# Adapter B matrices fetched per sample by DMA and split on chip, scaling moved into the rank mask, and the high halves of x moved to the scalar engine

A Trainium2 kernel in raw Bass, reviewed for correctness before it was run.

## The reference

~~~python
import numpy as np
import jax
import jax.numpy as jnp
def _softmax(x, axis=-1):
    return jax.nn.softmax(x, axis=axis)
def _gelu(x):
    return jax.nn.gelu(x, approximate=True)
def _silu(x):
    return jax.nn.silu(x)
def _sigmoid(x):
    return jax.nn.sigmoid(x)
def _layernorm(x, axis=-1, eps=1e-05):
    m = jnp.mean(x, axis=axis, keepdims=True)
    v = jnp.var(x, axis=axis, keepdims=True)
    return (x - m) / jnp.sqrt(v + eps)
def _scatter_add(tgt, idx, src, axis=0):
    return tgt.at[idx].add(src)
def _segment_sum(src, seg, n):
    return jax.ops.segment_sum(src, seg, n)
kernel_name = 'mk_cond_resid_d2_seqx_r4_1a746b'
def setup_inputs(seed: int=0):
    np.random.seed(seed)
    _w = jnp.asarray
    def _rec_inputs():
        import jax
        import jax.numpy as jnp
        _rk = jax.random.key(seed)
        x = -7.109e-05 + 0.9999 * jax.random.normal(jax.random.fold_in(_rk, 1), (32, 64, 512), jnp.float32)
        _lenS = 64 - jax.random.randint(jax.random.fold_in(_rk, 7), (32,), 0, max(1, 64 // 4) + 1, jnp.int32)
        _lenS2 = 64 - jax.random.randint(jax.random.fold_in(_rk, 8), (32,), 0, max(1, 64 // 4) + 1, jnp.int32)
        itok_B_1_198 = jax.random.randint(jax.random.fold_in(_rk, 11), (32,), 1, 199, jnp.int32)
        itok_B_0_6 = jax.random.randint(jax.random.fold_in(_rk, 12), (32,), 0, 7, jnp.int32)
        return (x, itok_B_1_198, itok_B_0_6)
    x, itok_B_1_198, itok_B_0_6 = _rec_inputs()
    def _L0_cond_setup():
        import jax, jax.numpy as jnp
        import numpy as np
        B, C, T = (128, 64, 512)
        S, D = (200, 64)
        key = jax.random.key(seed)
        k1, k2, k3 = jax.random.split(key, 3)
        x = jax.random.normal(k1, (B, C, T), dtype=jnp.float32)
        conditions = jax.random.randint(k2, (B,), 0, S, dtype=jnp.int64)
        weights = jax.random.normal(k3, (S, C, D), dtype=jnp.float32) / jnp.sqrt(jnp.float32(C))
        return {'x': x, 'conditions': conditions, 'weights': weights}
    _L0_cond_all = _L0_cond_setup()
    _L0_cond_in = {k: v for k, v in _L0_cond_all.items() if k in ('weights',)}
    del _L0_cond_all
    def _L1_cond_setup():
        import jax, jax.numpy as jnp
        import numpy as np
        B, T, D_IN, D_OUT = (16, 512, 512, 512)
        N_ADAPTERS, RANK = (8, 16)
        key = jax.random.key(seed)
        k_x, k_w, k_a, k_b, k_s, k_idx = jax.random.split(key, 6)
        x = jax.random.normal(k_x, (B, T, D_IN), dtype=jnp.float32)
        W = jax.random.normal(k_w, (D_OUT, D_IN), dtype=jnp.float32) * (1.0 / np.sqrt(D_IN))
        A = jax.random.normal(k_a, (N_ADAPTERS, RANK, D_IN), dtype=jnp.float32) * 0.02
        Bm = jax.random.normal(k_b, (N_ADAPTERS, D_OUT, RANK), dtype=jnp.float32) * 0.02
        scalings = jnp.ones((N_ADAPTERS,), dtype=jnp.float32)
        adapter_idx = jax.random.randint(k_idx, (B,), 0, N_ADAPTERS, dtype=jnp.int32)
        return {'x': x, 'W': W, 'A': A, 'Bm': Bm, 'scalings': scalings, 'adapter_idx': adapter_idx}
    _L1_cond_all = _L1_cond_setup()
    _L1_cond_in = {k: v for k, v in _L1_cond_all.items() if k in ('W', 'A', 'Bm', 'scalings')}
    del _L1_cond_all
    return {'x': x, 'itok_B_1_198': itok_B_1_198, 'itok_B_0_6': itok_B_0_6, 'L0_cond_weights': _L0_cond_in['weights'], 'L1_cond_W': _L1_cond_in['W'], 'L1_cond_A': _L1_cond_in['A'], 'L1_cond_Bm': _L1_cond_in['Bm'], 'L1_cond_scalings': _L1_cond_in['scalings']}
def reference(x, itok_B_1_198, itok_B_0_6, L0_cond_weights, L1_cond_W, L1_cond_A, L1_cond_Bm, L1_cond_scalings):
    import jax
    import jax.numpy as jnp
    def _L0_cond_ref(x, conditions, weights):
        import jax, jax.numpy as jnp
        import numpy as np
        B, C, T = (128, 64, 512)
        S, D = (200, 64)
        w = weights[conditions]
        return jnp.einsum('bct,bcd->bdt', x, w)
    def _L1_cond_ref(x, W, A, Bm, scalings, adapter_idx):
        import jax, jax.numpy as jnp
        import numpy as np
        B, T, D_IN, D_OUT = (16, 512, 512, 512)
        N_ADAPTERS, RANK = (8, 16)
        H = jnp.einsum('btd,od->bto', x, W)
        A_b = A[adapter_idx]
        B_b = Bm[adapter_idx]
        s_b = scalings[adapter_idx]
        xa = jnp.einsum('btd,brd->btr', x, A_b)
        delta = jnp.einsum('btr,bor->bto', xa, B_b)
        delta = jax.lax.stop_gradient(delta * s_b[:, None, None])
        return H + delta
    x = x + _L0_cond_ref(x, itok_B_1_198, L0_cond_weights)
    x = x + _L1_cond_ref(x, L1_cond_W, L1_cond_A, L1_cond_Bm, L1_cond_scalings, itok_B_0_6)
    return x
_drawn_inputs = setup_inputs
def setup_inputs(seed=0):
    import zlib
    import numpy as np
    out = dict(_drawn_inputs(seed))
    spreads = {'L1_cond_scalings': (1.0, 0.2)}
    factors = {}
    for name, (base, spread) in spreads.items():
        noise = np.random.default_rng([zlib.crc32(name.encode()), seed]).standard_normal(out[name].shape)
        drawn = base * np.exp(spread * noise) if base else spread * noise
        out[name] = jnp.asarray(drawn.astype(out[name].dtype))
    for name, factor in factors.items():
        out[name] = (out[name] * factor).astype(out[name].dtype)
    return out
~~~

## The kernel before

This version passed the check below.

~~~python
from contextlib import ExitStack
import concourse.bass as bass
from concourse import mybir
def adapted_residual_kernel(nc, xt, indices, w0, w_t, a_t, b_t, scales, out):
    fp32 = mybir.dt.float32
    fp32r = mybir.dt.float32r
    int32 = mybir.dt.int32
    ALU = mybir.AluOpType
    ACT = mybir.ActivationFunctionType
    ds = bass.ds
    TILES, P, WIDTH = xt.shape
    C = w0.shape[1]
    PER = P // C
    K = WIDTH // P
    RANK, ADAPTERS, OUT = b_t.shape
    AC = PER * RANK
    ROW = AC + OUT + AC
    HALF = (OUT + AC) // 2
    BANK = 512
    GROUPS = 4
    XBUFS = 3
    WARM_UP = 9
    READ = 2
    AHEAD = 6
    FIRST = (AC, 0)
    A_BANK = (1, 0)
    A_AT = BANK - HALF
    Z_PARTS = (((BANK - HALF, 0, HALF), (0, HALF, OUT - HALF)),
               ((BANK - HALF + AC, 0, HALF - AC), (0, HALF - AC, HALF)))
    BANK_AT = (BANK - HALF, 0)
    HH, HL, LH = 0, 1, 2
    PRODUCTS = [(n, k) for n in (HH, LH, HL) for k in range(K)]
    BATCHES = ((0, 1), (1, 2)) + tuple((t, t + 2) for t in range(2, TILES, 2))
    BATCH_OF = [next(i for i, (a, b) in enumerate(BATCHES) if a <= t < b) for t in range(TILES)]
    ctx = ExitStack()
    with ctx:
        def sb(name, shape, dt):
            return ctx.enter_context(nc.sbuf_tensor(name, shape, dt))
        def ps(name, shape):
            return ctx.enter_context(nc.psum_tensor(name, shape, fp32))
        def sem(name):
            return ctx.enter_context(nc.semaphore(name))
        index_sb = sb("index_sb", [1, 2, TILES * PER], int32)
        ident = sb("ident", [P, P], fp32)
        ident_r = sb("ident_r", [P, P], fp32r)
        own_rank = sb("own_rank", [P, AC], fp32)
        warm = sb("warm", [1, 2], fp32)
        w_raw = sb("w_raw", [P, K, OUT], fp32)
        moving = sb("moving", [P, 2, K, ROW], fp32r)
        a_raw = sb("a_raw", [P, ADAPTERS, K * RANK], fp32)
        a_table = sb("a_table", [P, ADAPTERS, 2, K * RANK], fp32r)
        scale_sb = sb("scale_sb", [P, 1], fp32)
        b_raw = sb("b_raw", [P, OUT], fp32)
        b_split = sb("b_split", [P, 2, OUT], fp32r)
        b_table = sb("b_table", [C, ADAPTERS, OUT], fp32)
        b_stack = sb("b_stack", [P, 2, OUT], fp32r)
        x_raw = sb("x_raw", [P, TILES, WIDTH], fp32)
        x_high = sb("x_high", [P, XBUFS, WIDTH], fp32r)
        x_low = sb("x_low", [P, XBUFS, WIDTH], fp32r)
        w0_sb = sb("w0_sb", [P, TILES, P], fp32)
        w0_high = sb("w0_high", [P, TILES, P], fp32r)
        w0_low = sb("w0_low", [P, TILES, P], fp32r)
        low_rank = sb("low_rank", [P, AC], fp32)
        low_rank_parts = sb("low_rank_parts", [P, PER, 2, 2, RANK], fp32r)
        low_rank_t = sb("low_rank_t", [P, 2, P], fp32r)
        z_high = sb("z_high", [P, 2, OUT], fp32r)
        z_low = sb("z_low", [P, 2, OUT], fp32r)
        out_sb = sb("out_sb", [P, TILES, OUT], fp32)
        z_ps = [ps(f"z_ps{i}", [P, 2, BANK]) for i in range(2)]
        out_ps = [ps(f"out_ps{i}", [P, OUT]) for i in range(2)]
        turned_ps = [ps(f"turned_ps{i}", [P, BANK]) for i in range(2)]
        index_loaded = sem("index_loaded")
        x_loaded = [sem(f"x_loaded{t}") for t in range(TILES)]
        w_loaded = [sem(f"w_loaded{k}") for k in range(K)]
        a_loaded = sem("a_loaded")
        b_loaded = sem("b_loaded")
        w0_loaded = [sem(f"w0_loaded{i}") for i in range(len(BATCHES))]
        b_table_loaded = sem("b_table_loaded")
        ident_step = sem("ident_step")
        ident_ready = sem("ident_ready")
        ident_r_ready = sem("ident_r_ready")
        own_rank_ready = sem("own_rank_ready")
        warm_ready = sem("warm_ready")
        w0_cleared = sem("w0_cleared")
        w_diag = sem("w_diag")
        w_high_ready = sem("w_high_ready")
        w_low_ready = sem("w_low_ready")
        a_high_ready = sem("a_high_ready")
        a_ready = sem("a_ready")
        a_cols_ready = sem("a_cols_ready")
        b_high_ready = sem("b_high_ready")
        b_low_ready = sem("b_low_ready")
        b_stack_ready = sem("b_stack_ready")
        x_high_ready = sem("x_high_ready")
        x_low_ready = sem("x_low_ready")
        w0_added = sem("w0_added")
        w0_high_ready = sem("w0_high_ready")
        w0_low_ready = sem("w0_low_ready")
        low_rank_done = sem("low_rank_done")
        low_rank_masked = sem("low_rank_masked")
        parts_high_ready = sem("parts_high_ready")
        parts_ready = sem("parts_ready")
        turned = sem("turned")
        low_rank_ready = sem("low_rank_ready")
        z_done = sem("z_done")
        z_high_ready = sem("z_high_ready")
        z_low_ready = sem("z_low_ready")
        out_done = sem("out_done")
        out_ready = sem("out_ready")
        last_ready = sem("last_ready")
        stored = sem("stored")
        block = ctx.enter_context(nc.Block())
        def read_indices(eng, kind, t, count, tiles):
            _, values = nc.values_load_multi_w_load_instructions(
                index_sb[0:1, kind, PER * t:PER * (t + tiles)], engines=(eng.engine,), min_val=0, max_val=count - 1)
            return [values[PER * i:PER * (i + 1)] for i in range(tiles)]
        def z_part(t, bank):
            at, col, n = Z_PARTS[t % 2][bank]
            return z_ps[t % 2][:, bank, at:at + n], col, n
        @block.sync
        def _(sync):
            def load_x(t):
                sync.dma_start(x_raw[:, t, :], xt[t]).then_inc(x_loaded[t], 16)
            def load_w(k):
                sync.dma_start(w_raw[:, k, :], w_t[k * P:(k + 1) * P, :]).then_inc(w_loaded[k], 16)
            def load_w0(which, t):
                for s in range(PER):
                    sync.dma_start(w0_sb[s * C:(s + 1) * C, t, s * C:(s + 1) * C],
                                   w0[ds(which[s], 1), :, :].rearrange("a c d -> (a c) d"),
                                   ).then_inc(w0_loaded[BATCH_OF[t]], 16)
            def store(t):
                sync.wait_ge(out_ready, t + 1)
                sync.dma_start(out[PER * t:PER * (t + 1), :, :].rearrange("s c l -> (s c) l"),
                               out_sb[:, t, :]).then_inc(stored, 16)
            sync.dma_start(index_sb[:], indices.rearrange("(a i) n -> a i n", a=1)).then_inc(index_loaded, 16)
            load_x(0)
            load_w(2)
            load_w(3)
            sync.wait_ge(index_loaded, 16)
            which = read_indices(sync, 0, 0, w0.shape[0], READ)
            sync.wait_ge(w0_cleared, 1)
            load_w0(which[0], 0)
            load_x(1)
            load_w0(which[1], 1)
            load_x(2)
            which = read_indices(sync, 0, 2, w0.shape[0], READ)
            load_w0(which[0], 2)
            load_w0(which[1], 3)
            for part, ready in ((0, b_high_ready), (1, b_low_ready)):
                sync.wait_ge(ready, 1)
                for g in (2 * part, 2 * part + 1):
                    sync.dma_start(b_table[g * RANK:(g + 1) * RANK, :, :],
                                   b_split[:, part, :].bitcast(fp32),
                                   ).then_inc(b_table_loaded, 16)
            load_x(3)
            for t in range(4, TILES):
                if t % READ == 0:
                    which = read_indices(sync, 0, t, w0.shape[0], READ)
                load_x(t)
                load_w0(which[t % READ], t)
                if t >= AHEAD:
                    store(t - AHEAD)
            for t in range(TILES - AHEAD, TILES - 1):
                store(t)
            last = TILES - 1
            sync.wait_ge(last_ready, 1)
            sync.dma_start(out[PER * last:, :, OUT // 2:].rearrange("s c l -> (s c) l"),
                           out_sb[:, last, OUT // 2:]).then_inc(stored, 16)
        @block.gpsimd
        def _(pool):
            nc.gpsimd.memset(ident[:], 0.0).then_inc(ident_step, 1)
            pool.wait_ge(ident_step, 1)
            nc.gpsimd.affine_select(out=ident[:], in_=ident[:], compare_op=ALU.not_equal, fill=1.0,
                                    base=0, pattern=[[-1, P]], channel_multiplier=1).then_inc(ident_ready, 1)
            pool.dma_start(b_raw[:], b_t.rearrange("r a n -> (r a) n")).then_inc(b_loaded, 16)
            pool.dma_start(scale_sb[:], scales).then_inc(b_loaded, 16)
            def add_diagonal(k):
                pool.wait_ge(w_loaded[k], 16)
                diag = w_raw[:, k, k * P:(k + 1) * P]
                nc.gpsimd.tensor_tensor(out=diag, in0=diag, in1=ident[:], op=ALU.add).then_inc(w_diag, 1)
            def take_a(which, t):
                at = 0 if t % 2 else AC + OUT
                if t >= 2:
                    pool.wait_ge(low_rank_done, t - 1)
                for s in range(PER):
                    dst = moving[:, :, :, at + s * RANK:at + (s + 1) * RANK].rearrange("p h k r -> p (h k) r")
                    src = a_table[:, ds(which[s], 1), :, :].rearrange("p a h (k r) -> p (a h k) r", k=K)
                    nc.gpsimd.tensor_copy(dst, src.bitcast(fp32)).then_inc(a_cols_ready, 1)
            def add_identity(i):
                first, end = BATCHES[i]
                pool.wait_ge(w0_loaded[i], 16 * PER * (end - first))
                every = ident[:].rearrange("p (a q) -> p a q", a=1).to_broadcast([P, end - first, P])
                nc.gpsimd.tensor_tensor(out=w0_sb[:, first:end, :], in0=w0_sb[:, first:end, :], in1=every,
                                        op=ALU.add).then_inc(w0_added, 1)
            pool.wait_ge(ident_ready, 1)
            pool.wait_ge(index_loaded, 16)
            which = read_indices(pool, 1, 0, ADAPTERS, READ)
            for k in range(K):
                add_diagonal(k)
            pool.wait_ge(a_ready, 1)
            take_a(which[0], 0)
            add_identity(0)
            take_a(which[1], 1)
            add_identity(1)
            for t in range(2, TILES):
                if t % READ == 0:
                    which = read_indices(pool, 1, t, ADAPTERS, READ)
                take_a(which[t % READ], t)
                if t % 2:
                    add_identity(BATCH_OF[t])
        @block.scalar
        def _(act):
            def load_w(k):
                act.dma_start(w_raw[:, k, :], w_t[k * P:(k + 1) * P, :]).then_inc(w_loaded[k], 16)
            load_w(0)
            load_w(1)
            act.dma_start(a_raw[:], a_t).then_inc(a_loaded, 16)
            act.wait_ge(warm_ready, 1)
            nc.scalar.activation(warm[0:1, 1:2], warm[0:1, 0:1], ACT.Copy)
            def high_of_w(k):
                act.wait_ge(w_diag, k + 1)
                nc.scalar.activation(moving[:, 0, k, AC:AC + OUT], w_raw[:, k, :], ACT.Copy).then_inc(w_high_ready, 1)
            def high_of_z(t):
                for bank in range(2):
                    z, col, n = z_part(t, bank)
                    act.wait_ge(z_done, 2 * t + bank + 1)
                    if bank == 0 and t >= 2:
                        act.wait_ge(out_done, t - 1)
                    nc.scalar.activation(z_high[:, t % 2, col:col + n], z, ACT.Copy).then_inc(z_high_ready, 1)
            def take_b(which, t):
                if t >= 2:
                    act.wait_ge(z_done, 2 * (t - 1))
                for s in range(PER):
                    nc.scalar.activation(b_stack[s * C:(s + 1) * C, t % 2, :],
                                         b_table[:, ds(which[s], 1), :].rearrange("p a n -> p (a n)"),
                                         ACT.Copy).then_inc(b_stack_ready, 1)
            def take_turned(t):
                act.wait_ge(turned, t + 1)
                nc.scalar.activation(low_rank_t[:, t % 2, :], turned_ps[t % 2][:, 0:P],
                                     ACT.Copy).then_inc(low_rank_ready, 1)
            def take_out(t):
                act.wait_ge(out_done, t + 1)
                nc.scalar.activation(out_sb[:, t, :], out_ps[t % 2][:], ACT.Copy).then_inc(out_ready, 1)
            high_of_w(0)
            high_of_w(1)
            high_of_w(2)
            high_of_w(3)
            act.wait_ge(a_loaded, 16)
            nc.scalar.activation(a_table[:, :, 0, :], a_raw[:], ACT.Copy).then_inc(a_high_ready, 1)
            act.wait_ge(b_loaded, 16 * 2)
            nc.scalar.activation(b_split[:, 0, :], b_raw[:], ACT.Copy, scale=scale_sb[:, 0:1]).then_inc(b_high_ready, 1)
            act.wait_ge(index_loaded, 16)
            which = read_indices(act, 1, 0, ADAPTERS, READ)
            take_turned(0)
            act.wait_ge(b_table_loaded, 16 * GROUPS)
            take_b(which[0], 0)
            high_of_z(0)
            take_b(which[1], 1)
            take_turned(1)
            for t in range(2, TILES):
                if t % READ == 0:
                    which = read_indices(act, 1, t, ADAPTERS, READ)
                high_of_z(t - 1)
                if t == 2:
                    take_out(0)
                take_b(which[t % READ], t)
                take_turned(t)
                take_out(t - 1)
            last = TILES - 1
            high_of_z(last)
            act.wait_ge(out_done, last + 1)
            nc.scalar.activation(out_sb[:, last, 0:OUT // 2], out_ps[last % 2][:, 0:OUT // 2],
                                 ACT.Copy).then_inc(out_ready, 1)
            act.wait_ge(out_ready, TILES)
            act.dma_start(out[PER * last:, :, 0:OUT // 2].rearrange("s c l -> (s c) l"),
                          out_sb[:, last, 0:OUT // 2]).then_inc(stored, 16)
            act.wait_ge(stored, 16 * (TILES + 1))
        @block.vector
        def _(dve):
            nc.vector.memset(w0_sb[:], 0.0).then_inc(w0_cleared, 1)
            nc.vector.memset(warm[:], 0.0).then_inc(warm_ready, 1)
            nc.vector.memset(own_rank[:], 0.0).then_inc(own_rank_ready, 1)
            dve.wait_ge(own_rank_ready, 1)
            for s in range(PER):
                nc.vector.memset(own_rank[s * C:(s + 1) * C, s * RANK:(s + 1) * RANK], 1.0).then_inc(own_rank_ready, 1)
            dve.wait_ge(ident_ready, 1)
            nc.vector.tensor_copy(ident_r[:], ident[:]).then_inc(ident_r_ready, 1)
            def high_of_x(t):
                dve.wait_ge(x_loaded[t], 16)
                if t >= XBUFS:
                    dve.wait_ge(z_done, 2 * (t - XBUFS) + 1)
                nc.vector.tensor_copy(x_high[:, t % XBUFS, :], x_raw[:, t, :]).then_inc(x_high_ready, 1)
            def low_of_x(t):
                dve.wait_ge(x_high_ready, t + 1)
                nc.vector.tensor_tensor(out=x_low[:, t % XBUFS, :], in0=x_raw[:, t, :],
                                        in1=x_high[:, t % XBUFS, :].bitcast(fp32),
                                        op=ALU.subtract).then_inc(x_low_ready, 1)
            def low_of_w(k):
                dve.wait_ge(w_high_ready, k + 1)
                nc.vector.tensor_tensor(out=moving[:, 1, k, AC:AC + OUT], in0=w_raw[:, k, :],
                                        in1=moving[:, 0, k, AC:AC + OUT].bitcast(fp32),
                                        op=ALU.subtract).then_inc(w_low_ready, 1)
            def split_w0(i):
                first, end = BATCHES[i]
                dve.wait_ge(w0_added, i + 1)
                nc.vector.tensor_copy(w0_high[:, first:end, :], w0_sb[:, first:end, :]).then_inc(w0_high_ready, 1)
                dve.wait_ge(w0_high_ready, i + 1)
                nc.vector.tensor_tensor(out=w0_low[:, first:end, :], in0=w0_sb[:, first:end, :],
                                        in1=w0_high[:, first:end, :].bitcast(fp32),
                                        op=ALU.subtract).then_inc(w0_low_ready, 1)
            def low_of_z(t):
                for bank in range(2):
                    z, col, n = z_part(t, bank)
                    dve.wait_ge(z_high_ready, 2 * t + bank + 1)
                    if bank == 0 and t >= 2:
                        dve.wait_ge(out_done, t - 1)
                    nc.vector.tensor_tensor(out=z_low[:, t % 2, col:col + n], in0=z,
                                            in1=z_high[:, t % 2, col:col + n].bitcast(fp32),
                                            op=ALU.subtract).then_inc(z_low_ready, 1)
            def split_low_rank(t):
                dve.wait_ge(low_rank_done, t + 1)
                nc.vector.tensor_tensor(out=low_rank[:], in0=z_ps[t % 2][:, A_BANK[t % 2], A_AT:A_AT + AC],
                                        in1=own_rank[:], op=ALU.mult).then_inc(low_rank_masked, 1)
                if t:
                    dve.wait_ge(turned, t)
                dve.wait_ge(low_rank_masked, t + 1)
                twice = low_rank[:].rearrange("p (s h r) -> p s h r", s=PER, h=1).to_broadcast([P, PER, 2, RANK])
                nc.vector.tensor_copy(low_rank_parts[:, :, :, 0, :], twice).then_inc(parts_high_ready, 1)
                dve.wait_ge(parts_high_ready, t + 1)
                nc.vector.tensor_tensor(out=low_rank_parts[:, :, :, 1, :], in0=twice,
                                        in1=low_rank_parts[:, :, :, 0, :].bitcast(fp32),
                                        op=ALU.subtract).then_inc(parts_ready, 1)
            high_of_x(0)
            low_of_x(0)
            low_of_w(0)
            low_of_w(1)
            low_of_w(2)
            low_of_w(3)
            dve.wait_ge(a_high_ready, 1)
            nc.vector.tensor_tensor(out=a_table[:, :, 1, :], in0=a_raw[:],
                                    in1=a_table[:, :, 0, :].bitcast(fp32),
                                    op=ALU.subtract).then_inc(a_ready, 1)
            dve.wait_ge(b_high_ready, 1)
            nc.vector.scalar_tensor_tensor(out=b_split[:, 1, :], in0=b_raw[:], scalar=scale_sb[:, 0:1],
                                           in1=b_split[:, 0, :].bitcast(fp32),
                                           op0=ALU.mult, op1=ALU.subtract).then_inc(b_low_ready, 1)
            high_of_x(1)
            low_of_x(1)
            split_w0(0)
            dve.wait_ge(own_rank_ready, 1 + PER)
            split_low_rank(0)
            high_of_x(2)
            low_of_x(2)
            split_w0(1)
            split_low_rank(1)
            low_of_z(0)
            high_of_x(3)
            low_of_x(3)
            for t in range(2, TILES):
                low_of_z(t - 1)
                split_low_rank(t)
                if t + 2 < TILES:
                    high_of_x(t + 2)
                    low_of_x(t + 2)
                if t % 2 == 0:
                    split_w0(BATCH_OF[t])
            last = TILES - 1
            low_of_z(last)
            dve.wait_ge(out_ready, TILES)
            nc.vector.tensor_copy(out_sb[:, last, OUT // 2:], out_ps[last % 2][:, OUT // 2:]).then_inc(last_ready, 1)
        @block.tensor
        def _(pe):
            def products(t, bank, which):
                at = FIRST[t % 2] + bank * HALF
                for n, k in which:
                    x = x_low if n == LH else x_high
                    if (n, k) == (HH, 0):
                        pe.wait_ge(x_high_ready, t + 1)
                    if (n, k) == (LH, 0):
                        pe.wait_ge(x_low_ready, t + 1)
                    if t == 0:
                        pe.wait_ge(w_low_ready if n == HL else w_high_ready, k + 1)
                    last = nc.tensor.matmul(z_ps[t % 2][:, bank, BANK_AT[bank]:BANK_AT[bank] + HALF],
                                            x[:, t % XBUFS, k * P:(k + 1) * P],
                                            moving[:, int(n == HL), k, at:at + HALF],
                                            start=((n, k) == PRODUCTS[0]), stop=((n, k) == PRODUCTS[-1]))
                return last
            def low_rank_bank(t):
                pe.wait_ge(a_cols_ready, PER * (t + 1))
                if t >= 2:
                    pe.wait_ge(z_low_ready, 2 * (t - 1))
                products(t, A_BANK[t % 2], PRODUCTS).then_inc(low_rank_done, 1)
            def turn(t):
                if t == 0:
                    pe.wait_ge(ident_r_ready, 1)
                pe.wait_ge(parts_ready, t + 1)
                if t >= 2:
                    pe.wait_ge(low_rank_ready, t - 1)
                nc.tensor.matmul(turned_ps[t % 2][:, 0:P], low_rank_parts[:].rearrange("p s q h r -> p (s q h r)"),
                                 ident_r[:], start=True, stop=True).then_inc(turned, 1)
            def delta(t):
                pe.wait_ge(low_rank_ready, t + 1)
                pe.wait_ge(b_stack_ready, PER * (t + 1))
                for bank in range(2):
                    z, col, n = z_part(t, bank)
                    nc.tensor.matmul(z, low_rank_t[:, t % 2, :], b_stack[:, t % 2, col:col + n],
                                     start=False, stop=True, skip_group_check=True).then_inc(z_done, 1)
            def layer0(t):
                pe.wait_ge(z_high_ready, 2 * (t + 1))
                pe.wait_ge(w0_high_ready, BATCH_OF[t] + 1)
                pe.wait_ge(w0_low_ready, BATCH_OF[t] + 1)
                if t >= 2:
                    pe.wait_ge(out_ready, t - 1)
                nc.tensor.matmul(out_ps[t % 2][:], w0_high[:, t, :], z_high[:, t % 2, :], start=True, stop=False)
                nc.tensor.matmul(out_ps[t % 2][:], w0_low[:, t, :], z_high[:, t % 2, :], start=False, stop=False)
                pe.wait_ge(z_low_ready, 2 * (t + 1))
                nc.tensor.matmul(out_ps[t % 2][:], w0_high[:, t, :], z_low[:, t % 2, :],
                                 start=False, stop=True).then_inc(out_done, 1)
            pe.wait_ge(ident_ready, 1)
            for _ in range(WARM_UP):
                nc.tensor.matmul(turned_ps[1][:, 0:P], ident[:], ident[:], start=True, stop=True)
            products(0, 1 - A_BANK[0], PRODUCTS[0:2 * K])
            pe.wait_ge(a_cols_ready, PER)
            products(0, A_BANK[0], PRODUCTS).then_inc(low_rank_done, 1)
            products(0, 1 - A_BANK[0], PRODUCTS[2 * K:])
            pe.wait_ge(a_cols_ready, PER * 2)
            products(1, A_BANK[1], PRODUCTS[0:K])
            turn(0)
            products(1, A_BANK[1], PRODUCTS[K:]).then_inc(low_rank_done, 1)
            products(1, 1 - A_BANK[1], PRODUCTS[0:2 * K])
            turn(1)
            delta(0)
            products(1, 1 - A_BANK[1], PRODUCTS[2 * K:])
            delta(1)
            layer0(0)
            for t in range(2, TILES):
                low_rank_bank(t)
                products(t, 1 - A_BANK[t % 2], PRODUCTS[0:2 * K])
                turn(t)
                layer0(t - 1)
                products(t, 1 - A_BANK[t % 2], PRODUCTS[2 * K:])
                delta(t)
            layer0(TILES - 1)
def kernel(x, itok_B_1_198, itok_B_0_6, L0_cond_weights, L1_cond_W, L1_cond_A, L1_cond_Bm, L1_cond_scalings):
    import numpy as np
    import concourse.bacc as bacc
    from concourse import mybir as mb
    from concourse.bass_utils import run_bass_kernel_spmd
    n_adapters, rank, d_in = L1_cond_A.shape
    samples, c, _ = x.shape
    P = 128
    K = d_in // P
    per = P // c
    arrays = {
        "xt": np.asarray(x).reshape(samples // per, P, K, P).transpose(0, 3, 2, 1).reshape(samples // per, P, d_in),
        "indices": np.stack([np.asarray(itok_B_1_198), np.asarray(itok_B_0_6)]),
        "w0": np.asarray(L0_cond_weights),
        "w_t": np.asarray(L1_cond_W).T,
        "a_t": np.asarray(L1_cond_A).reshape(n_adapters, rank, K, P).transpose(3, 0, 2, 1).reshape(P, n_adapters, K * rank),
        "b_t": np.asarray(L1_cond_Bm).transpose(2, 0, 1),
        "scales": np.tile(np.asarray(L1_cond_scalings), rank).reshape(rank * n_adapters, 1),
    }
    arrays = {name: np.ascontiguousarray(a) for name, a in arrays.items()}
    out_shape = np.asarray(x).shape
    nc = bacc.Bacc("TRN2", target_bir_lowering=False, num_devices=1)
    args = [nc.dram_tensor(name, a.shape, mb.dt.from_np(a.dtype), kind="ExternalInput").ap()
            for name, a in arrays.items()]
    args.append(nc.dram_tensor("out", out_shape, mb.dt.float32, kind="ExternalOutput").ap())
    adapted_residual_kernel(nc, *args)
    result = run_bass_kernel_spmd(nc, [arrays], core_ids=[0])
    return result.results[0]["out"]
~~~

## The change

The change drops the resident table of scaled, pre-split B matrices. The Pool queue instead fetches each sample's B by index, in four copies, into a four-slot ring, and a 0/1 row mask `low_rows` lets one ScalarE copy and one VectorE subtract leave high parts in the upper rows and low parts in the lower rows. The adapter scaling is written into a per-tile `own_rank` mask, so it is applied when the low-rank product is masked. Most `high_of_x` copies move from VectorE to ScalarE to balance the two engines.

~~~diff
--- before.py
+++ after.py
@@ -11,15 +11,16 @@
     TILES, P, WIDTH = xt.shape
     C = w0.shape[1]
     PER = P // C
     K = WIDTH // P
-    RANK, ADAPTERS, OUT = b_t.shape
+    ADAPTERS, RANK, OUT = b_t.shape
     AC = PER * RANK
     ROW = AC + OUT + AC
     HALF = (OUT + AC) // 2
     BANK = 512
     GROUPS = 4
     XBUFS = 3
+    BBUFS = 4
     WARM_UP = 9
     READ = 2
     AHEAD = 6
     FIRST = (AC, 0)
@@ -42,18 +43,18 @@
             return ctx.enter_context(nc.semaphore(name))
         index_sb = sb("index_sb", [1, 2, TILES * PER], int32)
         ident = sb("ident", [P, P], fp32)
         ident_r = sb("ident_r", [P, P], fp32r)
-        own_rank = sb("own_rank", [P, AC], fp32)
+        own_rank = sb("own_rank", [P, TILES, AC], fp32)
+        low_rows = sb("low_rows", [P, 1], fp32)
+        scale_sb = sb("scale_sb", [P, ADAPTERS], fp32)
         warm = sb("warm", [1, 2], fp32)
         w_raw = sb("w_raw", [P, K, OUT], fp32)
         moving = sb("moving", [P, 2, K, ROW], fp32r)
         a_raw = sb("a_raw", [P, ADAPTERS, K * RANK], fp32)
         a_table = sb("a_table", [P, ADAPTERS, 2, K * RANK], fp32r)
-        scale_sb = sb("scale_sb", [P, 1], fp32)
-        b_raw = sb("b_raw", [P, OUT], fp32)
-        b_split = sb("b_split", [P, 2, OUT], fp32r)
-        b_table = sb("b_table", [C, ADAPTERS, OUT], fp32)
+        b_raw = sb("b_raw", [P, BBUFS, OUT], fp32)
+        b_high = sb("b_high", [P, 2, OUT], fp32r)
         b_stack = sb("b_stack", [P, 2, OUT], fp32r)
         x_raw = sb("x_raw", [P, TILES, WIDTH], fp32)
         x_high = sb("x_high", [P, XBUFS, WIDTH], fp32r)
         x_low = sb("x_low", [P, XBUFS, WIDTH], fp32r)
@@ -72,11 +73,11 @@
         index_loaded = sem("index_loaded")
         x_loaded = [sem(f"x_loaded{t}") for t in range(TILES)]
         w_loaded = [sem(f"w_loaded{k}") for k in range(K)]
         a_loaded = sem("a_loaded")
-        b_loaded = sem("b_loaded")
+        scales_loaded = sem("scales_loaded")
+        b_loaded = [sem(f"b_loaded{i}") for i in range(BBUFS)]
         w0_loaded = [sem(f"w0_loaded{i}") for i in range(len(BATCHES))]
-        b_table_loaded = sem("b_table_loaded")
         ident_step = sem("ident_step")
         ident_ready = sem("ident_ready")
         ident_r_ready = sem("ident_r_ready")
         own_rank_ready = sem("own_rank_ready")
@@ -88,9 +89,9 @@
         a_high_ready = sem("a_high_ready")
         a_ready = sem("a_ready")
         a_cols_ready = sem("a_cols_ready")
         b_high_ready = sem("b_high_ready")
-        b_low_ready = sem("b_low_ready")
+        low_rows_ready = sem("low_rows_ready")
         b_stack_ready = sem("b_stack_ready")
         x_high_ready = sem("x_high_ready")
         x_low_ready = sem("x_low_ready")
         w0_added = sem("w0_added")
@@ -145,14 +146,8 @@
             load_x(2)
             which = read_indices(sync, 0, 2, w0.shape[0], READ)
             load_w0(which[0], 2)
             load_w0(which[1], 3)
-            for part, ready in ((0, b_high_ready), (1, b_low_ready)):
-                sync.wait_ge(ready, 1)
-                for g in (2 * part, 2 * part + 1):
-                    sync.dma_start(b_table[g * RANK:(g + 1) * RANK, :, :],
-                                   b_split[:, part, :].bitcast(fp32),
-                                   ).then_inc(b_table_loaded, 16)
             load_x(3)
             for t in range(4, TILES):
                 if t % READ == 0:
                     which = read_indices(sync, 0, t, w0.shape[0], READ)
@@ -171,10 +166,8 @@
             nc.gpsimd.memset(ident[:], 0.0).then_inc(ident_step, 1)
             pool.wait_ge(ident_step, 1)
             nc.gpsimd.affine_select(out=ident[:], in_=ident[:], compare_op=ALU.not_equal, fill=1.0,
                                     base=0, pattern=[[-1, P]], channel_multiplier=1).then_inc(ident_ready, 1)
-            pool.dma_start(b_raw[:], b_t.rearrange("r a n -> (r a) n")).then_inc(b_loaded, 16)
-            pool.dma_start(scale_sb[:], scales).then_inc(b_loaded, 16)
             def add_diagonal(k):
                 pool.wait_ge(w_loaded[k], 16)
                 diag = w_raw[:, k, k * P:(k + 1) * P]
                 nc.gpsimd.tensor_tensor(out=diag, in0=diag, in1=ident[:], op=ALU.add).then_inc(w_diag, 1)
@@ -185,8 +178,20 @@
                 for s in range(PER):
                     dst = moving[:, :, :, at + s * RANK:at + (s + 1) * RANK].rearrange("p h k r -> p (h k) r")
                     src = a_table[:, ds(which[s], 1), :, :].rearrange("p a h (k r) -> p (a h k) r", k=K)
                     nc.gpsimd.tensor_copy(dst, src.bitcast(fp32)).then_inc(a_cols_ready, 1)
+            def load_b(which, t):
+                if t >= BBUFS:
+                    pool.wait_ge(b_stack_ready, t - BBUFS + 1)
+                for s in range(PER):
+                    pool.dma_start(b_raw[s * C:(s + 1) * C, t % BBUFS, :],
+                                   b_t[ds(which[s], 1), :, :].to_broadcast([GROUPS, RANK, OUT]),
+                                   ).then_inc(b_loaded[t % BBUFS], 16)
+            def take_scale(which, t):
+                for s in range(PER):
+                    nc.gpsimd.tensor_copy(own_rank[s * C:(s + 1) * C, t, s * RANK:(s + 1) * RANK],
+                                          scale_sb[s * C:(s + 1) * C, ds(which[s], 1)].to_broadcast([C, RANK]),
+                                          ).then_inc(own_rank_ready, 1)
             def add_identity(i):
                 first, end = BATCHES[i]
                 pool.wait_ge(w0_loaded[i], 16 * PER * (end - first))
                 every = ident[:].rearrange("p (a q) -> p a q", a=1).to_broadcast([P, end - first, P])
@@ -196,17 +201,25 @@
             pool.wait_ge(index_loaded, 16)
             which = read_indices(pool, 1, 0, ADAPTERS, READ)
             for k in range(K):
                 add_diagonal(k)
+            load_b(which[0], 0)
             pool.wait_ge(a_ready, 1)
             take_a(which[0], 0)
+            pool.wait_ge(own_rank_ready, 1)
+            pool.wait_ge(scales_loaded, 16)
+            take_scale(which[0], 0)
+            load_b(which[1], 1)
             add_identity(0)
             take_a(which[1], 1)
+            take_scale(which[1], 1)
             add_identity(1)
             for t in range(2, TILES):
                 if t % READ == 0:
                     which = read_indices(pool, 1, t, ADAPTERS, READ)
+                load_b(which[t % READ], t)
                 take_a(which[t % READ], t)
+                take_scale(which[t % READ], t)
                 if t % 2:
                     add_identity(BATCH_OF[t])
         @block.scalar
         def _(act):
@@ -214,8 +227,10 @@
                 act.dma_start(w_raw[:, k, :], w_t[k * P:(k + 1) * P, :]).then_inc(w_loaded[k], 16)
             load_w(0)
             load_w(1)
             act.dma_start(a_raw[:], a_t).then_inc(a_loaded, 16)
+            act.dma_start(scale_sb[:], scales.rearrange("(a n) -> a n", a=1).to_broadcast([P, ADAPTERS]),
+                          ).then_inc(scales_loaded, 16)
             act.wait_ge(warm_ready, 1)
             nc.scalar.activation(warm[0:1, 1:2], warm[0:1, 0:1], ACT.Copy)
             def high_of_w(k):
                 act.wait_ge(w_diag, k + 1)
@@ -226,15 +241,19 @@
                     act.wait_ge(z_done, 2 * t + bank + 1)
                     if bank == 0 and t >= 2:
                         act.wait_ge(out_done, t - 1)
                     nc.scalar.activation(z_high[:, t % 2, col:col + n], z, ACT.Copy).then_inc(z_high_ready, 1)
-            def take_b(which, t):
-                if t >= 2:
-                    act.wait_ge(z_done, 2 * (t - 1))
-                for s in range(PER):
-                    nc.scalar.activation(b_stack[s * C:(s + 1) * C, t % 2, :],
-                                         b_table[:, ds(which[s], 1), :].rearrange("p a n -> p (a n)"),
-                                         ACT.Copy).then_inc(b_stack_ready, 1)
+            def high_of_b(t):
+                act.wait_ge(b_loaded[t % BBUFS], 16 * PER * (t // BBUFS + 1))
+                if t >= 2:
+                    act.wait_ge(b_stack_ready, t - 1)
+                nc.scalar.activation(b_high[:, t % 2, :], b_raw[:, t % BBUFS, :], ACT.Copy,
+                                     scale=low_rows[:, 0:1]).then_inc(b_high_ready, 1)
+            def high_of_x(t):
+                act.wait_ge(x_loaded[t], 16)
+                if t >= XBUFS:
+                    act.wait_ge(z_done, 2 * (t - XBUFS) + 1)
+                nc.scalar.activation(x_high[:, t % XBUFS, :], x_raw[:, t, :], ACT.Copy).then_inc(x_high_ready, 1)
             def take_turned(t):
                 act.wait_ge(turned, t + 1)
                 nc.scalar.activation(low_rank_t[:, t % 2, :], turned_ps[t % 2][:, 0:P],
                                      ACT.Copy).then_inc(low_rank_ready, 1)
@@ -246,25 +265,23 @@
             high_of_w(2)
             high_of_w(3)
             act.wait_ge(a_loaded, 16)
             nc.scalar.activation(a_table[:, :, 0, :], a_raw[:], ACT.Copy).then_inc(a_high_ready, 1)
-            act.wait_ge(b_loaded, 16 * 2)
-            nc.scalar.activation(b_split[:, 0, :], b_raw[:], ACT.Copy, scale=scale_sb[:, 0:1]).then_inc(b_high_ready, 1)
-            act.wait_ge(index_loaded, 16)
-            which = read_indices(act, 1, 0, ADAPTERS, READ)
+            act.wait_ge(low_rows_ready, 1 + PER)
+            high_of_b(0)
             take_turned(0)
-            act.wait_ge(b_table_loaded, 16 * GROUPS)
-            take_b(which[0], 0)
+            high_of_x(2)
             high_of_z(0)
-            take_b(which[1], 1)
+            high_of_b(1)
             take_turned(1)
+            high_of_x(3)
             for t in range(2, TILES):
-                if t % READ == 0:
-                    which = read_indices(act, 1, t, ADAPTERS, READ)
                 high_of_z(t - 1)
                 if t == 2:
                     take_out(0)
-                take_b(which[t % READ], t)
+                high_of_b(t)
+                if t + 2 < TILES:
+                    high_of_x(t + 2)
                 take_turned(t)
                 take_out(t - 1)
             last = TILES - 1
             high_of_z(last)
@@ -279,11 +296,12 @@
         def _(dve):
             nc.vector.memset(w0_sb[:], 0.0).then_inc(w0_cleared, 1)
             nc.vector.memset(warm[:], 0.0).then_inc(warm_ready, 1)
             nc.vector.memset(own_rank[:], 0.0).then_inc(own_rank_ready, 1)
-            dve.wait_ge(own_rank_ready, 1)
+            nc.vector.memset(low_rows[:], 0.0).then_inc(low_rows_ready, 1)
+            dve.wait_ge(low_rows_ready, 1)
             for s in range(PER):
-                nc.vector.memset(own_rank[s * C:(s + 1) * C, s * RANK:(s + 1) * RANK], 1.0).then_inc(own_rank_ready, 1)
+                nc.vector.memset(low_rows[s * C + C // 2:(s + 1) * C, :], 1.0).then_inc(low_rows_ready, 1)
             dve.wait_ge(ident_ready, 1)
             nc.vector.tensor_copy(ident_r[:], ident[:]).then_inc(ident_r_ready, 1)
             def high_of_x(t):
                 dve.wait_ge(x_loaded[t], 16)
@@ -316,12 +334,20 @@
                         dve.wait_ge(out_done, t - 1)
                     nc.vector.tensor_tensor(out=z_low[:, t % 2, col:col + n], in0=z,
                                             in1=z_high[:, t % 2, col:col + n].bitcast(fp32),
                                             op=ALU.subtract).then_inc(z_low_ready, 1)
+            def low_of_b(t):
+                dve.wait_ge(b_high_ready, t + 1)
+                if t >= 2:
+                    dve.wait_ge(z_done, 2 * (t - 1))
+                nc.vector.tensor_tensor(out=b_stack[:, t % 2, :], in0=b_raw[:, t % BBUFS, :],
+                                        in1=b_high[:, t % 2, :].bitcast(fp32),
+                                        op=ALU.subtract).then_inc(b_stack_ready, 1)
             def split_low_rank(t):
                 dve.wait_ge(low_rank_done, t + 1)
+                dve.wait_ge(own_rank_ready, 1 + PER * (t + 1))
                 nc.vector.tensor_tensor(out=low_rank[:], in0=z_ps[t % 2][:, A_BANK[t % 2], A_AT:A_AT + AC],
-                                        in1=own_rank[:], op=ALU.mult).then_inc(low_rank_masked, 1)
+                                        in1=own_rank[:, t, :], op=ALU.mult).then_inc(low_rank_masked, 1)
                 if t:
                     dve.wait_ge(turned, t)
                 dve.wait_ge(low_rank_masked, t + 1)
                 twice = low_rank[:].rearrange("p (s h r) -> p s h r", s=PER, h=1).to_broadcast([P, PER, 2, RANK])
@@ -339,29 +365,24 @@
             dve.wait_ge(a_high_ready, 1)
             nc.vector.tensor_tensor(out=a_table[:, :, 1, :], in0=a_raw[:],
                                     in1=a_table[:, :, 0, :].bitcast(fp32),
                                     op=ALU.subtract).then_inc(a_ready, 1)
-            dve.wait_ge(b_high_ready, 1)
-            nc.vector.scalar_tensor_tensor(out=b_split[:, 1, :], in0=b_raw[:], scalar=scale_sb[:, 0:1],
-                                           in1=b_split[:, 0, :].bitcast(fp32),
-                                           op0=ALU.mult, op1=ALU.subtract).then_inc(b_low_ready, 1)
             high_of_x(1)
             low_of_x(1)
             split_w0(0)
-            dve.wait_ge(own_rank_ready, 1 + PER)
             split_low_rank(0)
-            high_of_x(2)
+            low_of_b(0)
             low_of_x(2)
             split_w0(1)
             split_low_rank(1)
             low_of_z(0)
-            high_of_x(3)
+            low_of_b(1)
             low_of_x(3)
             for t in range(2, TILES):
                 low_of_z(t - 1)
                 split_low_rank(t)
+                low_of_b(t)
                 if t + 2 < TILES:
-                    high_of_x(t + 2)
                     low_of_x(t + 2)
                 if t % 2 == 0:
                     split_w0(BATCH_OF[t])
             last = TILES - 1
@@ -399,9 +420,9 @@
                 nc.tensor.matmul(turned_ps[t % 2][:, 0:P], low_rank_parts[:].rearrange("p s q h r -> p (s q h r)"),
                                  ident_r[:], start=True, stop=True).then_inc(turned, 1)
             def delta(t):
                 pe.wait_ge(low_rank_ready, t + 1)
-                pe.wait_ge(b_stack_ready, PER * (t + 1))
+                pe.wait_ge(b_stack_ready, t + 1)
                 for bank in range(2):
                     z, col, n = z_part(t, bank)
                     nc.tensor.matmul(z, low_rank_t[:, t % 2, :], b_stack[:, t % 2, col:col + n],
                                      start=False, stop=True, skip_group_check=True).then_inc(z_done, 1)
@@ -456,10 +477,10 @@
         "indices": np.stack([np.asarray(itok_B_1_198), np.asarray(itok_B_0_6)]),
         "w0": np.asarray(L0_cond_weights),
         "w_t": np.asarray(L1_cond_W).T,
         "a_t": np.asarray(L1_cond_A).reshape(n_adapters, rank, K, P).transpose(3, 0, 2, 1).reshape(P, n_adapters, K * rank),
-        "b_t": np.asarray(L1_cond_Bm).transpose(2, 0, 1),
-        "scales": np.tile(np.asarray(L1_cond_scalings), rank).reshape(rank * n_adapters, 1),
+        "b_t": np.asarray(L1_cond_Bm).transpose(0, 2, 1),
+        "scales": np.asarray(L1_cond_scalings),
     }
     arrays = {name: np.ascontiguousarray(a) for name, a in arrays.items()}
     out_shape = np.asarray(x).shape
     nc = bacc.Bacc("TRN2", target_bir_lowering=False, num_devices=1)
~~~

## The check

The check is the build for the chip, then a run in the instruction-level simulator with its race detector on. The run must end, and the outputs must be finite and agree with the reference within bounds. The ways it can end:

A. it passes
B. a data race: two accesses to the same memory (SBUF, PSUM or DRAM) that nothing orders, a PSUM bank conflict among them
C. a semaphore race: a wait that different increments can meet, or an increment or clear that is not ordered with a wait and can change what the wait sees
D. deadlock or hang: instructions wait on each other for ever, whether the build finds the cycle, the simulator stops, or the run times out
E. NaN or inf turns up in an output or on the way
F. wrong values: finite, but they differ from the reference by more than the check allows
G. a read of memory that was never written or still holds another tile's data, or an access out of bounds
H. the build refuses the kernel: no space, an operand or instruction that the hardware rules do not allow, or a check of the builder such as low-precision accumulation
I. the chip stops the program with an error

## The review, before the run

Sizes: TILES=16, PER=2, C=64, RANK=16, AC=32, BBUFS=4, XBUFS=3.

**x_high and x_low: the place that deserves the least trust.** `x_high_ready` is now raised by VectorE for tiles 0 and 1 and by ScalarE for tiles 2 to 15. If ScalarE's first increment could come early, a wait for 2 would be met by the wrong tile.
- It cannot come early. `high_of_x(2)` follows `take_turned(0)`, which waits for `turned` 1. That needs `turn(0)`, which waits for `parts_ready` 1 from `split_low_rank(0)`. VectorE reaches that only after `low_of_x(1)` has waited for `x_high_ready` 2.
- Slot reuse: ScalarE waits for `z_done` 2(t-3)+1, so every product of tile t-3 has finished. PE had already waited for `x_low_ready` t-2, so VectorE's read of the old `x_high` is over.
- VectorE's `low_of_x` no longer waits for the load or for `z_done` itself. It gets both through `x_high_ready` t+1. The guards `t + 2 < TILES` match on both engines.

**b_raw.** `load_b(t)` waits for `b_stack_ready` t-3, which is `low_of_b(t-4)`. That read follows ScalarE's read through `b_high_ready`. Each slot has its own semaphore. The wait `16 * PER * (t // BBUFS + 1)` needs both DMAs of the round, and the next round cannot start earlier. Slot 3 ends at 128 for t=15.

**b_high and b_stack.** `high_of_b(t)` waits for `b_stack_ready` t-1, the reader of tile t-2. `low_of_b(t)` waits for `z_done` 2(t-1), both delta matmuls of t-2. `delta` waits for t+1, matching one increment per tile.

**own_rank.** VectorE clears it and raises 1. Pool waits for 1, then adds two per tile. VectorE waits for 1+2(t+1), so the clear and both scale copies are done. Each tile has its own row, so nothing is reused. `scale_sb` is covered by `scales_loaded`. `low_rows` reaches 3 before ScalarE uses it.

**Deadlock.** At start-up, Pool's `take_scale(0)` needs only the clear and a DMA. `low_of_b(0)` needs `high_of_b(0)`, which precedes `take_turned(0)`. `delta(0)` therefore gets `b_stack_ready` 1, and `high_of_z(0)` follows. `low_of_x(3)` needs `high_of_x(3)`, which follows `turn(1)`; VectorE has already done `split_low_rank(1)`. In the steady loop ScalarE issues `high_of_b(t)` and `high_of_x(t+2)` before `take_turned(t)`, and neither needs later work. Pool's `load_b(t)` looks four tiles back. No cycle is found.

**PSUM.** The new ScalarE work reads SBUF only. `split_low_rank` still reads the A bank while PE fills the other, and `delta` remains behind `low_rank_ready`. No new same-bank overlap appears.

**Layout and values.** Stationary rows are (s, q, h, r). Rows 0–31 of each sample need B high and rows 32–63 need B low. With `low_rows` 0 there, the first half gives round(B-0); the second gives B-round(B). `b_t` is now (adapter, rank, out), matching the shape unpacking. Pool's indices are kind 1 with limit 8. Scaling xa by the row's own sample is algebraically the old result. All 128 partitions of `b_raw` and all of `own_rank` are written before use.

**Build.** SBUF comes to about 161 KiB per partition, under the roughly 208 KiB usable. Source [4,16,512] and destination [64,512] both hold 32768 elements; the earlier code already paired [128,512] with [16,8,512]. The destination keeps its partitions in one dimension. A register-indexed broadcast DMA from Pool is new here, so some doubt about the builder remains. Partition starts are 0, 32, 64 and 96. Matmul operands are still written as fp32r.

Chances: A 84%, B 3%, C 3%, D 2%, E 0.5%, F 2%, G 1%, H 4%, I 0.5%.

Forecast: A

## The result

The version failed with a data race.

~~~text
RaceCondition: Serialization hazard (Pool instruction with Q7 core 4 reading SBUF partitions 64-79 then Pool instruction with Q7 core 0 reading SBUF partitions 64-79): the earlier instruction is Pool instruction #15 and engine Pool is only synchronized with Pool instructions through #11 when the current instruction issues; two Q7 cores both reading, or both writing, the same 16 SBUF partitions at the same time can corrupt data and hang the Pool engine (seen on trn2 hardware). Make the Pool engine wait for the earlier instruction's completion before it issues the current one.
Earlier instruction:
I-633 :  PL TensorCopy out=[dt.float32r@moving_set+560:[[4608, 128], [576, 8], [1, 16]]] in=[dt.float32@a_table_set:R[Pool_tmp_638][[1024, 128], [1, 128]]]  update:S[a_cols_ready]++1
Current instruction:
I-647 :  PL TensorCopy out=[dt.float32@own_rank_set+32784:[[512, 64], [1, 16]]] in=[dt.float32@scale_sb_set:R[Pool_tmp_652][[8, 64], [0, 16]]]  update:S[own_rank_ready]++1
~~~

## The repair

A later version passed the same check. Against the failing version:

~~~diff
--- before.py
+++ after.py
@@ -44,13 +44,14 @@
         index_sb = sb("index_sb", [1, 2, TILES * PER], int32)
         ident = sb("ident", [P, P], fp32)
         ident_r = sb("ident_r", [P, P], fp32r)
-        own_rank = sb("own_rank", [P, TILES, AC], fp32)
+        own_rank = sb("own_rank", [P, AC], fp32)
         low_rows = sb("low_rows", [P, 1], fp32)
         scale_sb = sb("scale_sb", [P, ADAPTERS], fp32)
         warm = sb("warm", [1, 2], fp32)
         w_raw = sb("w_raw", [P, K, OUT], fp32)
         moving = sb("moving", [P, 2, K, ROW], fp32r)
         a_raw = sb("a_raw", [P, ADAPTERS, K * RANK], fp32)
+        a_scaled = sb("a_scaled", [P, ADAPTERS, K * RANK], fp32)
         a_table = sb("a_table", [P, ADAPTERS, 2, K * RANK], fp32r)
         b_raw = sb("b_raw", [P, BBUFS, OUT], fp32)
         b_high = sb("b_high", [P, 2, OUT], fp32r)
@@ -86,6 +87,7 @@
         w_diag = sem("w_diag")
         w_high_ready = sem("w_high_ready")
         w_low_ready = sem("w_low_ready")
+        a_scaled_ready = sem("a_scaled_ready")
         a_high_ready = sem("a_high_ready")
         a_ready = sem("a_ready")
         a_cols_ready = sem("a_cols_ready")
@@ -186,11 +188,6 @@
                     pool.dma_start(b_raw[s * C:(s + 1) * C, t % BBUFS, :],
                                    b_t[ds(which[s], 1), :, :].to_broadcast([GROUPS, RANK, OUT]),
                                    ).then_inc(b_loaded[t % BBUFS], 16)
-            def take_scale(which, t):
-                for s in range(PER):
-                    nc.gpsimd.tensor_copy(own_rank[s * C:(s + 1) * C, t, s * RANK:(s + 1) * RANK],
-                                          scale_sb[s * C:(s + 1) * C, ds(which[s], 1)].to_broadcast([C, RANK]),
-                                          ).then_inc(own_rank_ready, 1)
             def add_identity(i):
                 first, end = BATCHES[i]
                 pool.wait_ge(w0_loaded[i], 16 * PER * (end - first))
@@ -205,20 +202,15 @@
             load_b(which[0], 0)
             pool.wait_ge(a_ready, 1)
             take_a(which[0], 0)
-            pool.wait_ge(own_rank_ready, 1)
-            pool.wait_ge(scales_loaded, 16)
-            take_scale(which[0], 0)
             load_b(which[1], 1)
             add_identity(0)
             take_a(which[1], 1)
-            take_scale(which[1], 1)
             add_identity(1)
             for t in range(2, TILES):
                 if t % READ == 0:
                     which = read_indices(pool, 1, t, ADAPTERS, READ)
                 load_b(which[t % READ], t)
                 take_a(which[t % READ], t)
-                take_scale(which[t % READ], t)
                 if t % 2:
                     add_identity(BATCH_OF[t])
         @block.scalar
@@ -264,8 +256,8 @@
             high_of_w(1)
             high_of_w(2)
             high_of_w(3)
-            act.wait_ge(a_loaded, 16)
-            nc.scalar.activation(a_table[:, :, 0, :], a_raw[:], ACT.Copy).then_inc(a_high_ready, 1)
+            act.wait_ge(a_scaled_ready, 1)
+            nc.scalar.activation(a_table[:, :, 0, :], a_scaled[:], ACT.Copy).then_inc(a_high_ready, 1)
             act.wait_ge(low_rows_ready, 1 + PER)
             high_of_b(0)
             take_turned(0)
@@ -298,6 +290,9 @@
             nc.vector.memset(warm[:], 0.0).then_inc(warm_ready, 1)
             nc.vector.memset(own_rank[:], 0.0).then_inc(own_rank_ready, 1)
             nc.vector.memset(low_rows[:], 0.0).then_inc(low_rows_ready, 1)
+            dve.wait_ge(own_rank_ready, 1)
+            for s in range(PER):
+                nc.vector.memset(own_rank[s * C:(s + 1) * C, s * RANK:(s + 1) * RANK], 1.0).then_inc(own_rank_ready, 1)
             dve.wait_ge(low_rows_ready, 1)
             for s in range(PER):
                 nc.vector.memset(low_rows[s * C + C // 2:(s + 1) * C, :], 1.0).then_inc(low_rows_ready, 1)
@@ -344,9 +339,8 @@
                                         op=ALU.subtract).then_inc(b_stack_ready, 1)
             def split_low_rank(t):
                 dve.wait_ge(low_rank_done, t + 1)
-                dve.wait_ge(own_rank_ready, 1 + PER * (t + 1))
                 nc.vector.tensor_tensor(out=low_rank[:], in0=z_ps[t % 2][:, A_BANK[t % 2], A_AT:A_AT + AC],
-                                        in1=own_rank[:, t, :], op=ALU.mult).then_inc(low_rank_masked, 1)
+                                        in1=own_rank[:], op=ALU.mult).then_inc(low_rank_masked, 1)
                 if t:
                     dve.wait_ge(turned, t)
                 dve.wait_ge(low_rank_masked, t + 1)
@@ -360,10 +354,14 @@
             low_of_x(0)
             low_of_w(0)
             low_of_w(1)
+            dve.wait_ge(a_loaded, 16)
+            dve.wait_ge(scales_loaded, 16)
+            every = scale_sb[:].rearrange("p (a q) -> p a q", q=1).to_broadcast([P, ADAPTERS, K * RANK])
+            nc.vector.tensor_tensor(out=a_scaled[:], in0=a_raw[:], in1=every, op=ALU.mult).then_inc(a_scaled_ready, 1)
             low_of_w(2)
             low_of_w(3)
             dve.wait_ge(a_high_ready, 1)
-            nc.vector.tensor_tensor(out=a_table[:, :, 1, :], in0=a_raw[:],
+            nc.vector.tensor_tensor(out=a_table[:, :, 1, :], in0=a_scaled[:],
                                     in1=a_table[:, :, 0, :].bitcast(fp32),
                                     op=ALU.subtract).then_inc(a_ready, 1)
             high_of_x(1)
~~~

## Which parts matter

Each of these was run through the same check:

- only the part of the repair at lines 47 to 54 (from `own_rank = sb("own_rank", [P, TILES, AC], fp32)`) of the failing version: was refused by the build ("IndexError: too many indices for AP: access pattern is 2-dimensional, but 3 were indexed /   line 491, in kernel: adapted_residual_kernel(nc, *args) /   line 165, in adapted_residual_kernel: @block.gpsimd")
- only the part of the repair at lines 208 to 214 (from `pool.wait_ge(own_rank_ready, 1)`) of the failing version: failed with a data race ("RaceCondition: Single-core race (core 0) / READ(scale_sb) without proper synchronization with prior op WRITE(scale_sb) that updates scales_loaded to 16, but this READ only waited on scales_loaded >= 0. The prior op is SDMA packets on HWDGE queue of Activation (qActDynamicHW) engines 0,1,2,3,4,5,6,7,8,9,10,11,12,13,14,15 (#3 on engine 0). / Prior Instruction I-1476 : ACT DMACopy out=[dt.float32@scale_sb_set:[[8, 128], [1, 8]]] in=[dt.float32@scales_set:[[0, 128], [1, 8]]] queue=qActDynamicHW mode=Copy oob_is_err=True cce_op=AluOpType.bypass single_packet=")
- only the part of the repair at lines 301 to 349 (from `dve.wait_ge(low_rows_ready, 1)`) of the failing version: was refused by the build ("IndexError: slice (Some(16), Some(32), None) for dimension 1 is out of range [0, 16] for [128, 16, 32] /   line 492, in kernel: adapted_residual_kernel(nc, *args) /   line 295, in adapted_residual_kernel: @block.vector")
- the repair without its part at lines 301 to 349 (from `dve.wait_ge(low_rows_ready, 1)`) of the failing version: was refused by the build ("IndexError: too many indices for AP: access pattern is 2-dimensional, but 3 were indexed /   line 486, in kernel: adapted_residual_kernel(nc, *args) /   line 287, in adapted_residual_kernel: @block.vector")
- the repair without its part at lines 363 to 366 (from `low_of_w(2)`) of the failing version: deadlocked ("DeadlockException: Deadlock detected! / simulate(): machine quiescent with 18 timeline(s) still parked — deadlock: /   core 0 I-1320: parked on SemWait { wait: SyncWait { sync_type: semaphore, id: 145, ant_name: Some("a_scaled_ready"), wait_mode: sem_ge_imm, wait_value: Some(1), wait_reg: None }, receive_overhead_ns: 8 }")

## Why

**The fault.** `take_scale` puts two copies per tile on the Pool queue, each over only half of the partitions:

`nc.gpsimd.tensor_copy(own_rank[s * C:(s + 1) * C, t, s * RANK:(s + 1) * RANK],`

For s=1 the source `scale_sb[s * C:(s + 1) * C, ds(which[s], 1)]` and the destination both start at partition 64. Every Pool compute instruction of the version before covered partitions 0 to 127, so each Q7 core always met the same 16. The message names core 0 on partitions 64-79 for the new copy and core 4 on the same partitions for the earlier one. That fits cores counted from the instruction's first partition.

**Which instructions.**
- One partition of `moving` holds 2·4·576 = 4608 elements. Offset 560 is AC+OUT+RANK = 32+512+16, so the earlier copy is `take_a` of an even tile, s=1.
- One partition of `own_rank` holds 16·32 = 512 elements. Offset 32784 is 64·512 + 0·32 + 16, so the current copy is `take_scale` at t=0, s=1.
- `take_scale(which[0], 0)` stands before every even `take_a` except `take_a(which[0], 0)`, so the earlier copy is that one.

**Why nothing orders them.** Between the two stand `pool.wait_ge(own_rank_ready, 1)`, met by a VectorE memset, and `pool.wait_ge(scales_loaded, 16)`, met by a DMA on the Activation queue. Neither shows that a Pool instruction has finished.

The last wait that says anything about Pool is `pool.wait_ge(a_ready, 1)`. It reaches back through `a_high_ready` and `high_of_w(3)` to the fourth `add_diagonal`. The numbers fit if that is #11, the two DMAs of `load_b` are #12 and #13, and `take_a` is #14 and #15.

The s=0 copy raises nothing because it starts at partition 0, where both instructions give each core the same partitions. The two instructions share no bytes. The objection is to partitions.

**The repair.** The cure is the removal of `take_scale` and all its calls from the Pool queue. What remains there as compute covers all 128 partitions from 0, so the mapping never shifts. This removes the cause and does not merely quiet the check.

The rest keeps the values right. `own_rank` becomes a 0/1 mask again, written by VectorE. The scaling moves to `a_scaled`, where VectorE multiplies A before it is split; scaling A equals scaling its product with x. The fetched B, the `low_rows` mask, the broadcast DMAs and the ScalarE `high_of_x` stay as they were and pass, so they have no part in the failure.

**The runs of parts.** None isolates the cure.
- Lines 208 to 214 alone drop both waits and the `take_scale` calls for tiles 0 and 1, but leave the call in the loop. The run then stops on `READ(scale_sb)` with no wait for `scales_loaded`: a second race, made by taking only that piece.
- In the three refusals by the build, the declared shape of `own_rank` and its uses no longer agree, because only one side of the change was taken.
- The deadlock without lines 363 to 366 comes from `a_scaled_ready` having no producer.

**Not settled.** No run shows whether later tiles, or the full-width `add_identity(0)` after `take_scale`, would have been refused too; by the same reasoning they would. Completion waits on both sides of each s=1 copy might also do (not run).

## On a chip

By the tool's message, it could fail there: two Q7 cores reading, or both writing, the same 16 partitions at once "can corrupt data and hang the Pool engine (seen on trn2 hardware)". The Trainium skill's GPSIMD Engine Reference supports the missing order, since a core may start the next Pool instruction while other cores are still in the previous one. The harm from two reads, and core 0 serving partitions 64-79, rest on the message alone.

## The review in hindsight

The review forecast A and gave B 3%. The gap shows in the `own_rank` paragraph: "VectorE clears it and raises 1. Pool waits for 1, then adds two per tile." and later "Each tile has its own row, so nothing is reused." Those statements hold, but they concern the bytes of each buffer between different engines and say nothing about the order of Pool's own instructions. No Pool compute instruction was checked against another.

The deadlock paragraph says "Pool's `take_scale(0)` needs only the clear and a DMA". That is right as an argument about deadlock, and it also shows the gap: neither wait covers the `take_a` just before it. The review also wrote "Partition starts are 0, 32, 64 and 96" as a matter of legality, without asking which engine started where.

The code showed the change of pattern before any run. `memset(ident[:]`, `add_diagonal`, `take_a` and `add_identity` all span 128 partitions, while `take_scale` slices `s * C:(s + 1) * C`. The GPSIMD page warns that consecutive Pool instructions are no barrier between cores, which was reason to look. Its stated case is a read of what another core wrote, and it gives core k partitions 16k to 16k+15; the shifted mapping and the rule for two reads or two writes come only from the message.

The work on `x_high_ready`, the `b_raw` ring and the broadcast DMA was sound: those lines are unchanged in the version that passed.

## What to carry to other kernels

When a change adds a GpSimd instruction that starts at a partition other than 0, compare it with the GpSimd instructions around it: the same 16 partitions may fall to a different Q7 core. If they do, and both instructions read them or both write them, GpSimd needs a wait for the earlier instruction's completion or an explicit drain between the two, even when the two share no bytes and both only read. Waits met by other engines or by DMAs count only if they reach back to that instruction. Work on a partition slice can sometimes move to another engine, as the scaling did here, where it became a full-width VectorE multiply.
